# A change to a kernel

A Trainium2 kernel in raw Bass. Each change is traced through the code before it is run; then its result is given, and at the end why.

## The inputs

The reference program's inputs, by name, type and shape:

~~~text
L0_attn_hidden_states: float32 [8, 256, 256]
L0_attn_Wq: float32 [192, 256]
L0_attn_Wk: float32 [192, 256]
L0_attn_Wv: float32 [384, 256]
L0_attn_Wb: float32 [6, 256]
L0_attn_Wa: float32 [6, 256]
L0_attn_A_log: float32 [6]
L0_attn_dt_bias: float32 [6]
L0_attn_conv_wq: float32 [192, 4]
L0_attn_conv_wk: float32 [192, 4]
L0_attn_conv_wv: float32 [384, 4]
L0_attn_Wg: float32 [384, 256]
L0_attn_norm_w: float32 [64]
L0_attn_Wo: float32 [256, 384]
L0_ffn_weight: float32 [256, 256]
L0_ffn_rram_variation: float32 [256, 256]
~~~

## The kernel

This version passes the check below. Parts that the changes do not touch are left out, as marked.

~~~python
from contextlib import ExitStack
import concourse.bass as bass
from concourse import mybir
ALU = mybir.AluOpType
ACT = mybir.ActivationFunctionType
AX = mybir.AxisListType
F32 = mybir.dt.float32
I32 = mybir.dt.int32
BF16 = mybir.dt.bfloat16
P = 128
B, T, HID = 8, 256, 256
H, DK, DV, TAPS = 6, 32, 64, 4
CH = 32
NC = T // CH
PAIRS = B // 2
G3 = 3
U = G3 * NC
TOK = 2 * T
TT = TOK // P
KT = HID // P
CONV_TILES, GATE_TILES = 6, 3
VTILE_LO, VTILE_HI, VTILE_B = 3, 4, 5
HALF = CH // 2
CONV_DEPTH = 4
SLOT = [(j + CONV_DEPTH - 1) % CONV_DEPTH for j in range(CONV_TILES)]
UH = U // 2
AHEAD = 4
WB, MB = 5, 8
EPS_K = 1e-6
EPS_O = 1e-5 * DK
EPS_LN = 1e-5
TH_X, TH_W, SC_W = 0.33, 0.2, 0.6
RSQRT_MAGIC = 0x5F3759DF
C_QUARTER, C_REP, C_TRI, C_STRICT, C_ONES, C_IDENT = 0, 4, 132, 260, 388, 516
C_UPPER, C_ROWA, C_ROWB, C_LESS_B, C_NEG, C_EYE, C_END = 644, 676, 677, 678, 679, 711, 743
class OwnResults:
    def __init__(self, eng, sem):
        self.eng, self.sem, self.n = eng, sem, 0
    def counted(self, instruction):
        self.n += 1
        instruction.then_inc(self.sem, 1)
        return self.n
    def until(self, n):
        self.eng.wait_ge(self.sem, n)
    def __call__(self, instruction):
        self.until(self.counted(instruction))
def program(nc, x, x_t, w_proj, w_conv, w_ab, a_log, dt_bias, norm_w, w_out, w_ffn, w_rram, consts, out):
    ctx = ExitStack()
    with ctx:
        def sb(name, shape, dt=F32):
            return ctx.enter_context(nc.sbuf_tensor(name, shape, dt))
        def pb(name, shape, dt=F32):
            return ctx.enter_context(nc.psum_tensor(name, shape, dt))
        def sem(name):
            return ctx.enter_context(nc.semaphore(name))
        def view(flat, start, *sizes, dt=F32):
            n = 1
            for size in sizes:
                n *= size
            words = n if dt == F32 else n // 2
            v = flat[:, start:start + words]
            if dt != F32:
                v = v.bitcast(dt)
            names = "abcde"[:len(sizes)]
            return v.rearrange(f"p ({' '.join(names)}) -> p {' '.join(names)}",
                               **dict(zip(names[1:], sizes[1:])))
        cst = sb("cst", [P, C_END])
# ... lines 68 to 129 left out
        r_all = sb("r_all", [P, U + TT])
# ... lines 131 to 133 left out
        (v_o, v_n), (r_o, r_n), (t_o, t_n) = ((t[:, 0:U], t[:, U:]) for t in (v_all, r_all, t_all))
        o_ch = sb("o_ch", [P, GATE_TILES, TOK])
        hid = view(hid_buf, 0, TT, HID)
        x1 = view(x1_buf, 0, TT, HID)
        res = sb("res", [P, TT, HID])
# ... lines 139 to 141 left out
        stats = sb("stats", [P, TT, 6])
        mv = sb("mv", [P, TT, 2])
        shift = sb("shift", [P, TT])
        y_out = hid
        UF = U // 2
# ... lines 147 to 158 left out
        y_bank = (pc, po)
# ... lines 160 to 163 left out
        ld_const, ld_conv, ld_x0, ld_x, ld_wproj, ld_wrest, ld_small, ld_wout, ld_res, hid_moved = (
            sem(n) for n in ("ld_const", "ld_conv", "ld_x0", "ld_x", "ld_wproj", "ld_wrest", "ld_small",
                             "ld_wout", "ld_res", "hid_moved"))
        zeroed, vec_own, act_own, ffn_ready = (sem(n) for n in ("zeroed", "vec_own", "act_own", "ffn_ready"))
        proj_done, tile_out, silu_done, kc_part, on_scaled = (
            sem(n) for n in ("proj_done", "tile_out", "silu_done", "kc_part", "on_scaled"))
        conv_done = [sem(f"conv_done{j}") for j in range(CONV_TILES)]
        ab_done, abt_abs, soft_done, alog_exp, rep_in, rep_done, g_in, beta_in, cum_done, par_done = (
            sem(n) for n in ("ab_done", "abt_abs", "soft_done", "alog_exp", "rep_in",
                             "rep_done", "g_in", "beta_in", "cum_done", "par_done"))
        kq_tok_done, sq_done, gm_done, dexp_mm, dexp_done, dt_done, c2_done = (
            sem(n) for n in ("kq_tok_done", "sq_done", "gm_done", "dexp_mm", "dexp_done",
                             "dt_done", "c2_done"))
        v_tok_done, kc_done, qe_done, kg_done, ga_mm, at_done, x_done, x12_done = (
            sem(n) for n in ("v_tok_done", "kc_done", "qe_done", "kg_done", "ga_mm", "at_done",
                             "x_done", "x12_done"))
        x16_done, p_mm, p_done, merge_mm, tt_done = (
            sem(n) for n in ("x16_done", "p_mm", "p_done", "merge_mm", "tt_done"))
        wu_mm, wu_out, mq_mm, mq_in, decay_in, s_mm, s_done, o_mm, o_out = (
            sem(n) for n in ("wu_mm", "wu_out", "mq_mm", "mq_in", "decay_in", "s_mm", "s_done", "o_mm", "o_out"))
        gate_mm, gate_done = (sem(n) for n in ("gate_mm", "gate_done"))
        osq_done, on_done, og_done, y_mm, y_in, xq_done, xqt_mm, xqt_done, ffn_mm, ffn_in, out_done = (
            sem(n) for n in ("osq_done", "on_done", "og_done", "y_mm", "y_in", "xq_done", "xqt_mm",
                             "xqt_done", "ffn_mm", "ffn_in", "out_done"))
        norm_ready, normed = (sem(n) for n in ("norm_ready", "normed"))
        end_x, end_gated, end_y, end_ternary = (
            sem(n) for n in ("end_x", "end_gated", "end_y", "end_ternary"))
        end_turned, end_moved, end_ffn, end_out, end_stored = (
            sem(n) for n in ("end_turned", "end_moved", "end_ffn", "end_out", "end_stored"))
        N_SMALL = 4
        block = ctx.enter_context(nc.Block())
        def after(eng, semaphore, count, k, per_pair):
            eng.wait_ge(semaphore, k * per_pair + count)
        def spread(kind, n):
            moves = []
            for q in range(4):
                rows = slice(32 * q, 32 * q + 32)
                src = fr[rows, 1 + n, 0:n_tiles // 2 * 8 * H].rearrange(
                    "p (k b n h c) -> p k b n h c", k=2, b=2, n=2, c=4)
                dst = par[rows, kind, :].rearrange("p (k g n c) -> p k g n c", k=PAIRS, g=G3, n=2)
                for kp in range(2):
                    moves.append((dst[:, 2 * n + kp, 0:2, :, :].rearrange("p g n c -> p (g n) c"),
                                  src[:, kp, :, :, kind * H + q, :].rearrange("p b n c -> p (b n) c")))
                moves.append((dst[:, 2 * n:2 * n + 2, 2, :, :], src[:, :, q // 2, :, kind * H + 4 + q % 2, :]))
            return moves
        def first(k):
            return k == 0
        def last(k):
            return k == PAIRS - 1
        @block.sync
        def _(sp):
            sp.dma_start(wproj[:, :, 0:P], w_proj.rearrange("k p n -> p k n")[:, :, 0:P]).then_inc(ld_wproj, 16)
            sp.dma_start(xt[:, :, 0:TOK], x_t.rearrange("k p n -> p k n")[:, :, 0:TOK]).then_inc(ld_x0, 16)
            sp.dma_start(wproj[:, :, P:], w_proj.rearrange("k p n -> p k n")[:, :, P:]).then_inc(ld_wrest, 16)
            sp.dma_start(wab[:, :, :], w_ab.rearrange("k p n -> p k n")).then_inc(ld_small, 16)
            sp.dma_start(nw[:, :], norm_w).then_inc(ld_small, 16)
            sp.dma_start(alog[:, :], a_log.to_broadcast([P, H])).then_inc(ld_small, 16)
            sp.dma_start(dtb[:, :], dt_bias.to_broadcast([P, H])).then_inc(ld_small, 16)
            sp.dma_start(xt[:, :, TOK:], x_t.rearrange("k p n -> p k n")[:, :, TOK:]).then_inc(ld_x, 16)
            sp.dma_start(wf[:, :, :], w_ffn.rearrange("k p n -> p k n")).then_inc(hid_moved, 16)
            sp.dma_start(wr[:, :, :], w_rram.rearrange("k p n -> p k n")).then_inc(hid_moved, 16)
            sp.dma_start(wout[:, :, :], w_out.rearrange("k p n -> p k n")).then_inc(ld_wout, 16)
            x_pairs = x.rearrange("(q b) t c -> q (b t) c", b=2)
            out_pairs = out.rearrange("(q b) t c -> q (b t) c", b=2)
            def load_residual(k):
                if not first(k):
                    after(sp, y_in, 0, k, 2)
                sp.dma_start(res[:, :, :], x_pairs[k, :, :].rearrange(
                    "(n p) c -> p n c", p=P)).then_inc(ld_res, 16)
            def store(k):
                for n in range(2):
                    after(sp, out_done, n + 1, k, 2)
                    sp.dma_start(out_pairs[k, n * T:(n + 1) * T, :].rearrange(
                        "(n p) c -> p n c", p=P), y_out[:, 2 * n:2 * n + 2, :]).then_inc(hid_moved, 16)
            load_residual(0)
            for k in range(1, PAIRS - 1):
                load_residual(k)
                store(k - 1)
            sp.wait_ge(tt_done, PAIRS)
            sp.dma_start(end_x1.rearrange("p b s c -> p (b s) c"), x_pairs[PAIRS - 1, :, :].rearrange(
                "(n p) c -> p n c", p=P)).then_inc(end_x, 16)
            out_last = out_pairs[PAIRS - 1, :, :].rearrange("(b s p) c -> p b s c", b=2, s=2)
            store(PAIRS - 2)
            for s in range(2):
                sp.wait_ge(end_out, 2 * (s + 1))
                sp.dma_start(out_last[:, :, s, :], end_hid[:, :, s, :]).then_inc(end_stored, 16)
            sp.wait_ge(hid_moved, 16 * 2 * PAIRS)
            sp.wait_ge(end_stored, 32)
        @block.tensor
        def _(pe):
            def by_head(out, stationary, moving, **flags):
                for h in range(4):
                    rows = slice(32 * h, 32 * h + 32)
                    mm = pe.matmul(out[rows], stationary[rows], moving[rows], **flags)
                return mm
            def project(k, j):
                if not first(k):
                    if j < 2:
                        after(pe, dexp_done, 0, k, 1)
                if not (first(k) and j < 2):
                    after(pe, tile_out, j - 1, k, CONV_TILES)
                for t in range(KT):
                    mm = pe.matmul(pj[:, j % 2, :], wproj[:, t, j * P:(j + 1) * P],
                                   xt[:, t, k * TOK:(k + 1) * TOK], start=(t == 0), stop=(t == KT - 1))
                mm.then_inc(proj_done, 1)
            def gates(k, j):
                if j < 2 and not last(k):
                    after(pe, tile_out, CONV_TILES, k + 1, CONV_TILES)
                if j == 2:
                    after(pe, gate_done, 1, k, GATE_TILES)
                for t in range(KT):
                    w = CONV_TILES + j
                    mm = pe.matmul(pj[:, j % 2, :], wproj[:, t, w * P:(w + 1) * P],
                                   xt[:, t, k * TOK:(k + 1) * TOK], start=(t == 0), stop=(t == KT - 1))
                mm.then_inc(gate_mm, 1)
# ... lines 279 to 293 left out
            def chunk_products(k, g):
                if g == 0 or first(k):
                    after(pe, silu_done, 3, k, CONV_TILES)
                if not first(k):
                    after(pe, mq_in, g + 1, k - 1, 3)
                    if g == 2:
                        after(pe, o_out, NC // 2, k - 1, NC // 2)
                for c in range(NC):
                    mm = by_head(fr[:, g, c * 2 * CH:(c + 1) * 2 * CH], kq[:, g, 0, c * CH:(c + 1) * CH],
                                 kq[:, g, :, c * CH:(c + 1) * CH], start=True, stop=True)
                mm.then_inc(ga_mm, 1)
            def merge(k):
                after(pe, x12_done, 1, k, 1)
                after(pe, x16_done, 1, k, 2)
                after(pe, at_done, 1, k, 1)
                for u in range(U):
                    mm = by_head(fr[:, 2, u * HALF:(u + 1) * HALF], x12[:, u, :], x16_t[:, u, :],
                                 start=True, stop=True)
                mm.then_inc(p_mm, 1)
            def merge_second(k):
                after(pe, x16_done, 2, k, 2)
                after(pe, p_done, 1, k, 1)
                if not first(k):
                    after(pe, xqt_done, 0, k, 1)
                for u in range(U):
                    mm = by_head(pg[:, u * HALF:(u + 1) * HALF], p_sb[:, u, :], x16[:, u, :],
                                 start=True, stop=True)
                mm.then_inc(merge_mm, 1)
            def solved(k, b):
                if b == 0:
                    after(pe, tt_done, 1, k, 1)
                    after(pe, kc_done, 1, k, 1)
                    after(pe, v_tok_done, 1, k, 1)
                    if not first(k):
                        after(pe, y_in, 0, k, 2)
                if b == 2 and not first(k):
                    after(pe, ffn_in, 0, k, 2)
                for n in range(b * WB, min(U, (b + 1) * WB)):
                    c, g, i = n // G3, n % G3, n - b * WB
                    mm = by_head(wu_bank[b][:, i * 96:(i + 1) * 96], t_t[:, g * NC + c, :], kr[:, c, g, :],
                                 start=True, stop=True)
                mm.then_inc(wu_mm, 1)
            def transitions(k, b):
                after(pe, wu_out, 3 + b, k, 5)
                if b == 0:
                    after(pe, kg_done, 1, k, 1)
                    after(pe, at_done, 1, k, 1)
                for n in range(b * MB, (b + 1) * MB):
                    i = n - b * MB
                    mm = by_head(fr[:, b, i * 64:(i + 1) * 64], wu[:, n, 0:DK], kga[:, k % 2, n // G3, n % G3, :],
                                 start=True, stop=True)
                mm.then_inc(mq_mm, 1)
            def new_state(k, c):
                if c < 2:
                    after(pe, wu_out, c + 1, k, 5)
                    after(pe, kg_done, 1, k, 1)
                for g in range(G3):
                    mm = by_head(s_bank[c % 2][:, g * DV:(g + 1) * DV], kga[:, k % 2, c, g, 0:DK],
                                 wu[:, c * G3 + g, DK:], start=(g == 0), stop=(c == 0), skip_group_check=True)
                if c == 0:
                    mm.then_inc(s_mm, 1)
            def carried_state(k, c):
                after(pe, s_done, c, k, NC - 1)
                after(pe, mq_in, min(3, (c * G3 + 2) // MB + 1), k, 3)
                if c == NC - 1:
                    return
                for g in range(G3):
                    mm = by_head(s_bank[c % 2][:, g * DV:(g + 1) * DV], mq[:, c * G3 + g, 0:DK],
                                 s_sb[:, c % 2, g * DV:(g + 1) * DV], start=False, stop=True, skip_group_check=True)
                mm.then_inc(s_mm, 1)
            def heads_out(k, c):
# ... lines 365 to 371 left out
                    after(pe, o_out, c // 2 - 1, k, NC // 2)
                for g in range(G3):
                    mm = by_head(bank[:, at + g * DV:at + (g + 1) * DV], kga[:, k % 2, c, g, DK:],
                                 wu[:, c * G3 + g, DK:], start=(c % 2 == 0 and g == 0), stop=(c == 0),
                                 skip_group_check=True)
                if c > 0:
                    for g in range(G3):
                        mm = by_head(bank[:, at + g * DV:at + (g + 1) * DV], mq[:, c * G3 + g, DK:],
                                     s_sb[:, c % 2, g * DV:(g + 1) * DV], start=False, stop=True,
                                     skip_group_check=True)
                if c % 2:
                    mm.then_inc(o_mm, 1)
            def project_out(k, part):
                if part == 0:
                    after(pe, og_done, GATE_TILES, k, GATE_TILES)
                for n in range(2 * part, 2 * part + 2):
                    for j in range(GATE_TILES):
                        mm = pe.matmul(y_bank[part][:, (n % 2) * HID:(n % 2 + 1) * HID],
                                       o_ch[:, j, n * P:(n + 1) * P], wout[:, j, :],
                                       start=(j == 0), stop=(j == GATE_TILES - 1))
                    if n % 2:
                        mm.then_inc(y_mm, 1)
            def feed_forward(k):
                after(pe, xq_done, 1, k, 1)
                after(pe, gate_done, GATE_TILES, k, GATE_TILES)
                for n in range(TT):
                    for t in range(KT):
                        mm = pe.transpose(pg[:, :].bitcast(BF16)[:, (n * KT + t) * P:(n * KT + t + 1) * P],
                                          xq[:, n, t * P:(t + 1) * P], identb[:, :])
                mm.then_inc(xqt_mm, 1)
            def feed_forward_products(k, part):
                if part == 0:
                    after(pe, xqt_done, 1, k, 1)
                    if not last(k):
                        after(pe, at_done, 1, k + 1, 1)
                for n in range(2 * part, 2 * part + 2):
                    for t in range(KT):
                        for w in range(3):
# ... lines 410 to 412 left out
                    if n % 2:
                        mm.then_inc(ffn_mm, 1)
            def end_project_out(s):
                pe.wait_ge(end_gated, GATE_TILES * (s + 1))
                for b in range(2):
                    for j in range(GATE_TILES):
                        mm = pe.matmul(y_bank[s][:, b * HID:(b + 1) * HID],
                                       o_ch[:, j, b * T + s * P:b * T + (s + 1) * P], wout[:, j, :],
                                       start=(j == 0), stop=(j == GATE_TILES - 1))
                mm.then_inc(end_y, 1)
            def end_transposes(s):
                pe.wait_ge(end_ternary, s + 1)
                for b in range(2):
                    for t in range(KT):
                        mm = pe.transpose(turn_bank[s].bitcast(BF16)[:, (b * KT + t) * P:(b * KT + t + 1) * P],
                                          end_xq[:, b, s, t * P:(t + 1) * P], identb[:, :])
                mm.then_inc(end_turned, 1)
            def end_feed_forward(s):
                pe.wait_ge(end_moved, s + 1)
                for b in range(2):
                    for t in range(KT):
                        for w in range(3):
                            mm = pe.matmul(fr[:, s, b * HID:(b + 1) * HID],
                                           end_xq_t[:, s, (b * KT + t) * P:(b * KT + t + 1) * P],
                                           wsplit[:, w, t, :], start=(t == 0 and w == 0),
                                           stop=(t == KT - 1 and w == 2))
                mm.then_inc(end_ffn, 1)
            def turn(k, front):
# ... lines 441 to 452 left out
                for c in range(1, NC):
                    carried_state(k, c)
                    if c < NC - 2:
                        new_state(k, c + 1)
                    heads_out(k, c)
                    at = c - 4 if front else c - 1
                    if 0 <= at < GATE_TILES:
                        gates(k, at)
                if front:
                    exponents(k + 1)
                    for g in range(G3):
                        chunk_products(k + 1, g)
                    if not last(k + 1):
                        project(k + 2, 0)
                        project(k + 2, 1)
                    project_out(k, 0)
                    project_out(k, 1)
                    if not last(k + 1):
                        project(k + 2, 2)
                    feed_forward(k)
                    feed_forward_products(k, 0)
                    feed_forward_products(k, 1)
                    merge(k + 1)
                    if not last(k + 1):
                        project(k + 2, 3)
            pe.wait_ge(ld_wproj, 16)
            pe.wait_ge(ld_x0, 16)
            project(0, 0)
# ... lines 481 to 522 left out
        def _(act):
            act.dma_start(wconv[:, :, :], w_conv.rearrange("j p m -> p j m")).then_inc(ld_conv, 16)
            act.dma_start(cst[:, :], consts).then_inc(ld_const, 16)
            def tile_out_of_psum(k, j):
                after(act, proj_done, j + 1, k, CONV_TILES)
                if not first(k) or j >= CONV_DEPTH:
                    after(act, silu_done, j + 1 - CONV_DEPTH if j >= CONV_DEPTH else 0, k, CONV_TILES)
                bank = pj[:, j % 2, :].rearrange("p (b t) -> p b t", b=2)
                act.activation(raw[:, SLOT[j], :, TAPS - 1:], bank, ACT.Copy)
                act.activation(conv[:, SLOT[j], :, :], bank, ACT.Identity,
                               scale=wconv[:, j, TAPS - 1:TAPS]).then_inc(tile_out, 1)
            def silu(k, j):
                after(act, conv_done[j], 1, k, 1)
# ... lines 536 to 542 left out
                A, N = slice(0, 64), slice(64, P)
# ... lines 544 to 558 left out
            def exp_d(k):
                after(act, dexp_mm, 1, k, 1)
                for n in range(2):
                    e = act.activation(dexp[:, n * UH:(n + 1) * UH, :].rearrange("p u t -> p (u t)"),
                                       pj[:, n, 0:UH * CH], ACT.Exp)
                e.then_inc(dexp_done, 1)
            def square(k):
                after(act, kq_tok_done, 1, k, 1)
                if not first(k):
                    after(act, og_done, 0, k - 1, GATE_TILES)
                act.activation(sq_tok[:, :, :, :, :].rearrange("p g k c d -> p (g k c d)"),
                               kq_tok[:, :, :, :, :].rearrange("p g k c d -> p (g k c d)"),
                               ACT.Square).then_inc(sq_done, 1)
            def upper_right(k):
                after(act, x_done, 1, k, 1)
                if not first(k):
                    after(act, p_mm, 0, k, 1)
                act.activation(x12[:, :, HALF:CH], x_m[:, :, HALF:CH], ACT.Identity,
                               scale=cst[:, C_ROWA:C_ROWA + 1]).then_inc(x12_done, 1)
            def merge_out(k):
                if not first(k):
                    after(act, merge_mm, 0, k, 1)
                after(act, p_mm, 1, k, 1)
                act.activation(p_sb[:, :, 0:HALF], fr[:, 2, 0:U * HALF].rearrange("p (u t) -> p u t", u=U),
                               ACT.Copy).then_inc(p_done, 1)
            def solved_out(k, b):
                after(act, wu_mm, b + 1, k, 5)
                n = min(U, (b + 1) * WB) - b * WB
                act.activation(wu[:, b * WB:b * WB + n, :].rearrange("p u x -> p (u x)"), wu_bank[b][:, 0:n * 96],
                               ACT.Copy).then_inc(wu_out, 1)
            def state_out(k, c):
                after(act, s_mm, c + 1, k, NC - 1)
                act.activation(s_sb[:, (c + 1) % 2, :], s_bank[c % 2][:, 0:G3 * DV], ACT.Copy).then_inc(s_done, 1)
            def heads_out(k, n):
                after(act, o_mm, n + 1, k, NC // 2)
                if n == 0 and not first(k):
                    after(act, on_done, 0, k, 1)
                act.activation(o_all[:, :, 2 * n:2 * n + 2, :].rearrange("p g c v -> p c g v"),
                               o_bank[n % 2][:, 0:2 * G3 * DV].rearrange("p (c g v) -> p c g v", c=2, g=G3),
                               ACT.Copy).then_inc(o_out, 1)
            def heads_square(k, n):
                after(act, o_out, n + 1, k, NC // 2)
                if n == 0 and not first(k):
                    after(act, on_scaled, 0, k, 1)
                act.activation(o_sq[:, :, 2 * n:2 * n + 2, :], o_all[:, :, 2 * n:2 * n + 2, :],
                               ACT.Square).then_inc(osq_done, 1)
            def gate_silu(k, j):
                after(act, gate_mm, j + 1, k, GATE_TILES)
                if j == 0:
                    if not first(k):
                        after(act, og_done, 0, k, GATE_TILES)
                    if not last(k):
                        after(act, c2_done, 1, k + 1, 1)
                act.activation(gate[:, j, :], pj[:, j % 2, :], ACT.Silu).then_inc(gate_done, 1)
            def normalize(k, n):
                after(act, norm_ready, n + 1, k, 2)
                dst = (x1, y_out)[n]
                for i in range(TT):
                    e = act.activation(dst[:, i, :], hid[:, i, :], ACT.Identity, scale=r_n[:, i:i + 1],
                                       bias=shift[:, i:i + 1])
                    if n and i % 2:
                        e.then_inc(out_done, 1)
                if not n:
                    e.then_inc(normed, 1)
            def end_move(s):
                act.wait_ge(end_turned, s + 1)
                act.activation(end_xq_t[:, s, :], turn_bank[s].bitcast(BF16)[:, 0:2 * KT * P],
                               ACT.Copy).then_inc(end_moved, 1)
            def ternary_out(k):
                after(act, xqt_mm, 1, k, 1)
                act.activation(xq_t.rearrange("p n t q -> p (n t q)"),
                               pg[:, :].bitcast(BF16), ACT.Copy).then_inc(xqt_done, 1)
            def turn(k, front):
                merge_out(k)
                if front and not first(k):
                    tile_out_of_psum(k + 1, 3)
                if front:
# ... lines 636 to 691 left out
            act.activation(abt[:, :, 0:H], abt[:, :, 0:H], ACT.Ln, bias=1.0).then_inc(soft_done, 1)
            act.activation(abt[:, :, H:2 * H], ab[:, :, H:2 * H], ACT.Tanh, scale=0.5).then_inc(soft_done, 1)
            act.wait_ge(rep_done, 1)
            for dst, src in spread(1, 1):
                act.activation(dst, src, ACT.Copy).then_inc(beta_in, 1)
            act.wait_ge(g_in, 12)
            for dst, src in spread(1, 0):
                act.activation(dst, src, ACT.Copy).then_inc(beta_in, 1)
            square(0)
            act.wait_ge(cum_done, 1)
# ... lines 702 to 713 left out
        def _(pool):
# ... lines 715 to 719 left out
            def units(v):
                return v.unsqueeze(2).to_broadcast([P, U, CH])
            def g_masked(k):
                if first(k):
                    pool.wait_ge(g_in, 24)
                else:
                    after(pool, silu_done, 3, k, CONV_TILES)
                    after(pool, dt_done, 0, k, 1)
                pool.tensor_tensor(gm[:, :, :], units(par[:, 0, k * U:(k + 1) * U]), upper, ALU.mult).then_inc(gm_done, 1)
            pool.wait_ge(ld_const, 16)
            pool.tensor_copy(identb[:, :], cst[:, C_IDENT:C_IDENT + P]).then_inc(ffn_ready, 1)
            pool.tensor_copy(negb[:, :], cst[:, C_NEG:C_NEG + CH]).then_inc(ffn_ready, 1)
            for k in range(PAIRS):
                g_masked(k)
        @block.vector
        def _(dve):
            own = OwnResults(dve, vec_own)
            def rsqrt_estimate(y, v, t):
                own(dve.tensor_scalar(t.bitcast(I32), v.bitcast(I32), 1, None, ALU.logical_shift_right))
                own(dve.tensor_scalar(y.bitcast(I32), t.bitcast(I32), -1, RSQRT_MAGIC, ALU.mult, ALU.add))
            def rsqrt_newton(y, v, t):
                own(dve.tensor_tensor(t, y, y, ALU.mult))
                own(dve.scalar_tensor_tensor(out=t, in0=t, scalar=-0.5, in1=v, op0=ALU.mult, op1=ALU.mult))
                own(dve.scalar_tensor_tensor(out=y, in0=t, scalar=1.5, in1=y, op0=ALU.add, op1=ALU.mult))
            def rsqrt_cubic(y, v, t):
                own(dve.tensor_tensor(t, y, y, ALU.mult))
                own(dve.tensor_tensor(t, t, v, ALU.mult))
                own(dve.scalar_tensor_tensor(out=t, in0=t, scalar=-10.0 / 3.0, in1=t, op0=ALU.add, op1=ALU.mult))
                own(dve.tensor_scalar(t, t, 0.375, 1.875, ALU.mult, ALU.add))
                own(dve.tensor_tensor(y, t, y, ALU.mult))
            def rsqrt(y, v, t):
                rsqrt_estimate(y, v, t)
                for _ in range(3):
                    rsqrt_newton(y, v, t)
            def conv_taps(k, j):
                after(dve, tile_out, j + 1, k, CONV_TILES)
                for m in range(TAPS - 1):
                    d = SLOT[j]
                    e = dve.scalar_tensor_tensor(out=conv[:, d, :, :], in0=raw[:, d, :, m:m + T],
                                                 scalar=wconv[:, j, m:m + 1], in1=conv[:, d, :, :],
                                                 op0=ALU.mult, op1=ALU.add)
                    if m < TAPS - 2:
                        own(e)
                    else:
                        e.then_inc(conv_done[j], 1)
            def kq_to_tokens(k):
                after(dve, silu_done, 3, k, CONV_TILES)
                if not first(k):
                    after(dve, ffn_mm, 0, k - 1, 2)
                dve.transpose(kq_tok[:, :, :, :, :].rearrange("p g k c d -> p (g k c d)"),
                              kq[:, :, :, :].rearrange("p g k t -> p (g k t)")).then_inc(kq_tok_done, 1)
            def v_to_tokens(k):
                after(dve, silu_done, CONV_TILES, k, CONV_TILES)
                if not first(k):
                    after(dve, wu_mm, 0, k, 5)
                for h in range(2):
                    e = dve.transpose(kr[:, :, :, DK + 32 * h:DK + 32 * h + 32].rearrange("p c g v -> p g c v"),
                                      v_ch[:, :, h, :].rearrange("p g (c t) -> p g c t", c=NC))
                e.then_inc(v_tok_done, 1)
            def pair_row(i, k):
                return par[:, i, k * U:(k + 1) * U]
# ... lines 781 to 799 left out
            def by_group(v):
                return v.rearrange("p c g d -> p g c d")
            def scaled_operands(k):
                def rows(v):
                    return v.rearrange("p (g c) -> p g c", g=G3).unsqueeze(3).to_broadcast([P, G3, NC, DK])
# ... lines 805 to 816 left out
            def chunk_matrices(k):
                after(dve, dexp_done, 1, k, 1)
                dve.tensor_tensor(dt_m[:, :, :], dexp[:, :, :], c2[:, :].unsqueeze(2).to_broadcast([P, U, CH]),
                                  ALU.mult).then_inc(dt_done, 1)
                after(dve, dt_done, 1, k, 1)
                after(dve, ga_mm, G3, k, G3)
                if not first(k):
                    after(dve, x12_done, 0, k, 1)
                prod = fr[:, :, :].rearrange("p g (c k t) -> p g c k t", c=NC, k=2)
                chunks = dt_m[:, :, :].rearrange("p (g c) t -> p g c t", g=G3)
                dve.tensor_tensor(x_m.rearrange("p (g c) t -> p g c t", g=G3), prod[:, :, :, 0, :], chunks,
                                  ALU.mult).then_inc(x_done, 1)
                dve.tensor_tensor(by_group(kga[:, k % 2, :, :, DK:]), prod[:, :, :, 1, :], chunks,
                                  ALU.mult).then_inc(at_done, 1)
                after(dve, x_done, 1, k, 1)
                own(dve.scalar_tensor_tensor(out=l16[:, :, 0:U].rearrange("p t u -> p u t"), in0=x_m[:, :, HALF:CH],
                                             scalar=cst[:, C_LESS_B:C_LESS_B + 1], in1=x_m[:, :, 0:HALF],
                                             op0=ALU.mult, op1=ALU.subtract))
                after(dve, qe_done, 1, k, 1)
                own(dve.transpose(columns[:, :, :, :].rearrange("p c h i -> p (c h i)"),
                                  l16[:, :, :].rearrange("p t u -> p (t u)")))
                own(dve.memset(diagonal, 1.0))
# ... lines 839 to 841 left out
            def substitute(j):
                rows = HALF - 1 - j
                grid = [P, rows, 2, j]
                step = prod16[:, 0:2 * j * rows].rearrange("p (c h i) -> p c h i", c=rows, h=2)
                right = columns[:, j + 1:HALF, :, 0:j]
                own(dve.tensor_tensor(step, columns[:, j:j + 1, :, 0:j].to_broadcast(grid),
                                      columns[:, j + 1:HALF, :, j:j + 1].to_broadcast(grid), ALU.mult))
                own(dve.tensor_tensor(right, right, step, ALU.add))
            def inverse_to_rows(k):
                if not first(k):
                    after(dve, merge_mm, 0, k, 1)
                dve.transpose(x16_t[:, :, :].rearrange("p u i -> p i u"),
                              columns[:, :, :, :].rearrange("p c h i -> p i h c")).then_inc(x16_done, 1)
                dve.transpose(x16[:, :, :].rearrange("p u c -> p c u"),
                              columns[:, :, :, :].rearrange("p c h i -> p c (h i)")).then_inc(x16_done, 1)
            def inverse(k):
                def scale(v):
                    return v.unsqueeze(2).to_broadcast([P, U, HALF])
                after(dve, x16_done, 2, k, 2)
# ... lines 861 to 865 left out
                own(dve.scalar_tensor_tensor(out=right, in0=x16[:, 0:U, :], scalar=cst[:, C_ROWB:C_ROWB + 1],
                                             in1=pg[:, 0:U * HALF].rearrange("p (u t) -> p u t", u=U),
                                             op0=ALU.mult, op1=ALU.subtract))
                dve.tensor_tensor(right, right, scale(norm[:, :]), ALU.mult).then_inc(tt_done, 1)
            def transition_sum(k, b):
                after(dve, mq_mm, b + 1, k, 3)
                after(dve, qe_done, 1, k, 1)
                after(dve, decay_in, 1, k, 1)
                units = slice(b * MB, (b + 1) * MB)
                dve.tensor_tensor(mq[:, units, :].rearrange("p u x -> p (u x)"), fr[:, b, :],
                                  ad[:, :, :, :].rearrange("p c g x -> p (c g) x")[:, units, :].rearrange(
                                      "p u x -> p (u x)"), ALU.add).then_inc(mq_in, 1)
            def head_eps(k):
                dve.tensor_scalar(eps_o[:, :, :], ss[:, :, 1, :], EPS_O, EPS_O * EPS_K, ALU.mult, ALU.add)
            def head_norm(k):
# ... lines 881 to 890 left out
                if not first(k):
                    after(dve, y_mm, 0, k, 2)
                for h in range(2):
                    own(dve.transpose(
                        o_ch[:, h, :].rearrange("p (c t) -> p c t", t=CH),
                        o_all[:, 0:2, :, h * 32:(h + 1) * 32].rearrange("p g c v -> p (g c) v")))
                for h in range(2):
                    for b in range(2):
                        e = dve.transpose(
                            o_ch[64 * h:64 * h + 64, 2, b * T:(b + 1) * T].rearrange("p (c t) -> p c t", t=CH),
                            o_all[64 * b:64 * b + 64, 2, :, h * 32:(h + 1) * 32])
                e.then_inc(on_done, 1)
            def gated(k):
                after(dve, on_done, 1, k, 1)
                after(dve, gate_done, GATE_TILES, k, GATE_TILES)
                for j in range(GATE_TILES):
                    dve.scalar_tensor_tensor(out=o_ch[:, j, :], in0=o_ch[:, j, :], scalar=nw[:, j:j + 1],
                                             in1=gate[:, j, :], op0=ALU.mult, op1=ALU.mult).then_inc(og_done, 1)
            def moments(src):
                for n in range(TT):
                    read = own.counted(dve.bn_stats(stats[:, n, :], src[:, n, :]))
                own.until(read)
                for n in range(TT):
                    read = own.counted(dve.bn_aggr(mv[:, n, :], stats[:, n, :]))
                own.until(read)
                own(dve.tensor_scalar(v_n, mv[:, :, 1], EPS_LN, None, ALU.add))
            def shifts():
                dve.scalar_tensor_tensor(out=shift[:, :], in0=mv[:, :, 0], scalar=-1.0, in1=r_n, op0=ALU.mult,
                                         op1=ALU.mult).then_inc(norm_ready, 1)
            def attention_sum(k, n):
                if n == 0:
                    dve.wait_ge(ld_res, (k + 1) * 16)
                    after(dve, hid_moved, 32, k, 32)
                after(dve, y_mm, n + 1, k, 2)
                dve.tensor_tensor(hid[:, 2 * n:2 * n + 2, :].rearrange("p n c -> p (n c)"), y_bank[n][:, :],
                                  res[:, 2 * n:2 * n + 2, :].rearrange("p n c -> p (n c)"),
                                  ALU.add).then_inc(y_in, 1)
            def first_norm(k):
                after(dve, y_in, 2, k, 2)
                moments(hid)
                rsqrt(r_n, v_n, t_n)
                shifts()
            def ternary(k):
                after(dve, normed, 1, k, 1)
                if not last(k):
                    after(dve, kg_done, 1, k + 1, 1)
                own(dve.tensor_scalar(pos[:, :, :], x1[:, :, :], TH_X, None, ALU.is_gt))
                dve.scalar_tensor_tensor(out=xq[:, :, :], in0=x1[:, :, :], scalar=-TH_X, in1=pos[:, :, :],
                                         op0=ALU.is_lt, op1=ALU.subtract).then_inc(xq_done, 1)
            def feed_forward_sum(k):
                for n in range(2):
                    after(dve, ffn_mm, n + 1, k, 2)
                    dve.tensor_tensor(hid[:, 2 * n:2 * n + 2, :].rearrange("p n c -> p (n c)"), fr[:, n, :],
                                      x1[:, 2 * n:2 * n + 2, :].rearrange("p n c -> p (n c)"),
                                      ALU.add).then_inc(ffn_in, 1)
            head_v, head_r = ([a[:, UF:U], a[:, 0:UF]] for a in (v_all, r_all))
            def end_head_sums(s):
                chunks = slice(s * NC // 2, (s + 1) * NC // 2)
                m = m_o[:, 0:UF].rearrange("p (g c) -> p g c", g=G3)
                after(dve, osq_done, (s + 1) * NC // 4, PAIRS - 1, NC // 2)
                own(dve.tensor_reduce(m, o_sq[:, :, chunks, :], AX.X, ALU.add))
                own(dve.scalar_tensor_tensor(out=head_v[s].rearrange("p (g c) -> p g c", g=G3), in0=m,
                                             scalar=1.0 / DV, in1=eps_o[:, :, chunks], op0=ALU.mult, op1=ALU.add))
            def end_head_scale(s):
                part = o_all[:, :, s * NC // 2:(s + 1) * NC // 2, :]
                factor = head_r[s].rearrange("p (g c) -> p g c", g=G3).unsqueeze(3)
                own(dve.tensor_tensor(part, part, factor.to_broadcast([P, G3, NC // 2, DV]), ALU.mult))
            def end_to_channels(s):
                chunks = slice(s * NC // 2, (s + 1) * NC // 2)
                dve.wait_ge(y_mm, 2 * (PAIRS - 1))
                for h in range(2):
                    for b in range(2):
                        cols = slice(b * T + s * P, b * T + (s + 1) * P)
                        own.counted(dve.transpose(o_ch[:, h, cols].rearrange("p (c t) -> p c t", t=CH),
                                                  o_all[:, b, chunks, h * 32:(h + 1) * 32]))
                        e = own.counted(dve.transpose(
                            o_ch[64 * h:64 * h + 64, 2, cols].rearrange("p (c t) -> p c t", t=CH),
                            o_all[64 * b:64 * b + 64, 2, chunks, h * 32:(h + 1) * 32]))
                own.until(e)
            def end_gate(s):
                dve.wait_ge(gate_done, GATE_TILES * PAIRS)
                for j in range(GATE_TILES):
                    o_half, g_half = (a[:, j, :].rearrange("p (b s t) -> p b s t", b=2, s=2)[:, :, s, :]
                                      for a in (o_ch, gate))
                    dve.scalar_tensor_tensor(out=o_half, in0=o_half, scalar=nw[:, j:j + 1], in1=g_half,
                                             op0=ALU.mult, op1=ALU.mult).then_inc(end_gated, 1)
            def end_factors(s):
                for b in range(2):
                    e = own.counted(dve.bn_stats(stats[:, b, :], end_hid[:, b, s, :]))
                own.until(e)
                for b in range(2):
                    e = own.counted(dve.bn_aggr(mv[:, b, :], stats[:, b, :]))
                own.until(e)
                own(dve.tensor_scalar(v_n[:, 0:2], mv[:, 0:2, 1], EPS_LN, None, ALU.add))
                rsqrt(r_n[:, 0:2], v_n[:, 0:2], t_n[:, 0:2])
# ... lines 986 to 999 left out
            def end_second_norm(s):
                dve.wait_ge(end_ffn, s + 1)
                own(dve.tensor_tensor(end_hid[:, :, s, :], fr[:, s, :].rearrange("p (b c) -> p b c", b=2),
                                      end_x1[:, :, s, :], ALU.add))
                end_factors(s)
                for b in range(2):
                    dve.tensor_scalar(end_hid[:, b, s, :], end_hid[:, b, s, :], mv[:, b, 0:1], r_n[:, b:b + 1],
                                      ALU.subtract, ALU.mult).then_inc(end_out, 1)
            def turn(k, front):
# ... lines 1009 to 1023 left out
                if not front:
                    return
                conv_taps(k + 1, 4)
                conv_taps(k + 1, 5)
                factors(k + 1, not first(k))
                scaled_operands(k + 1)
                v_to_tokens(k + 1)
                head_norm(k)
                gated(k)
                chunk_matrices(k + 1)
                for j in range(1, 7):
                    substitute(j)
                attention_sum(k, 0)
                attention_sum(k, 1)
                first_norm(k)
                for j in range(7, 10):
                    substitute(j)
                ternary(k)
                for j in range(10, HALF - 1):
                    substitute(j)
                inverse_to_rows(k + 1)
                feed_forward_sum(k)
                after(dve, ffn_in, 2, k, 2)
                moments(hid)
            dve.wait_ge(ld_conv, 16)
            for j in (0, 1):
                conv_taps(0, j)
            for j in range(2, CONV_TILES):
                conv_taps(0, j)
            dve.wait_ge(ld_small, 16 * N_SMALL)
            dve.wait_ge(ab_done, 1)
            own(dve.tensor_copy(ab[:, :, :].rearrange("p n h -> p (n h)"), fr[:, 0, 0:B * T // P * 2 * H]))
            z = ab[:, :, 0:H]
            own(dve.tensor_tensor(z, z, dtb[:, :].unsqueeze(1).to_broadcast([P, B * T // P, H]), ALU.add))
            own(dve.tensor_scalar(abt[:, :, H:], z, -1.0, None, ALU.mult))
            dve.tensor_tensor(abt[:, :, 0:H], z, abt[:, :, H:], ALU.min).then_inc(abt_abs, 1)
            kq_to_tokens(0)
            dve.wait_ge(soft_done, 2)
            dve.wait_ge(alog_exp, 1)
            own(dve.scalar_tensor_tensor(out=z, in0=z, scalar=0.0, in1=abt[:, :, 0:H], op0=ALU.max, op1=ALU.add))
            own(dve.scalar_tensor_tensor(out=z, in0=z, scalar=-1.0,
                                         in1=alog[:, :].unsqueeze(1).to_broadcast([P, B * T // P, H]),
# ... lines 1066 to 1073 left out
            for dst, src in spread(0, 0):
                dve.tensor_copy(dst, src).then_inc(g_in, 1)
            dve.wait_ge(beta_in, 12)
            for dst, src in spread(0, 1):
                dve.tensor_copy(dst, src).then_inc(g_in, 1)
            v_to_tokens(0)
            dve.wait_ge(par_done, 3)
# ... lines 1081 to 1088 left out
            inverse_to_rows(0)
            dve.wait_ge(hid_moved, 32)
            own(dve.tensor_scalar(wtmp[:, :, :], wf[:, :, :], TH_W, SC_W, ALU.is_gt, ALU.mult))
            own(dve.tensor_scalar(wf[:, :, :], wf[:, :, :], -TH_W, -SC_W, ALU.is_lt, ALU.mult))
# ... lines 1093 to 1101 left out
            for s in range(2):
# ... lines 1103 to 1106 left out
                end_gate(s)
            dve.wait_ge(out_done, 2 * (PAIRS - 1))
            end_first_norm(0)
            end_first_norm(1)
# ... lines 1111 to 1131 left out
def kernel(L0_attn_hidden_states, L0_attn_Wq, L0_attn_Wk, L0_attn_Wv, L0_attn_Wb, L0_attn_Wa, L0_attn_A_log,
# ... lines 1133 to 1137 left out
    def whole(a):
        return np.ascontiguousarray(np.asarray(a))
# ... lines 1140 to 1144 left out
    def tiles(q, k, v):
        q, k, v = np.asarray(q), np.asarray(k), np.asarray(v)
        return np.concatenate([q[a_rows], k[a_rows], q[b_rows], k[b_rows], v[v_rows]])
# ... lines 1148 to 1164 left out
    aps = {name: nc.dram_tensor(name, a.shape, mybir.dt.from_np(a.dtype), kind="ExternalInput").ap()
           for name, a in arrays.items()}
    out = nc.dram_tensor("out", (B, T, HID), F32, kind="ExternalOutput").ap()
# ... lines 1168 to 1170 left out
~~~

## The check

Each version is built for the chip and then run in the instruction-level simulator with its race detector on. The run must end, and the outputs must be finite and agree with the reference within bounds. A version can fail by a data race, a semaphore race, a deadlock, NaN or inf, wrong values, a read of memory that it has not written, or a refusal by the build. The simulator fills memory that was never written with NaN and refuses most reads of bytes that still belong to an earlier tile. The race detector takes semaphore waits and drains, with what follows from them, as order. Queue order serves between TensorE's matmuls and transposes, except in the row-tile case below; on another engine it does not order a compute instruction's write after an earlier compute instruction's read, whatever the distance. It also counts as data races, when nothing orders them, two engines on one PSUM bank and 32-partition quadrant, reads included; two matmuls from different row tiles of one tiling mode into one bank and quadrant; and two Pool instructions in which different Q7 cores both read or both write the same 16 partitions, the cores being counted from each operand's start partition. A wait on an engine's compute instruction covers its earlier compute instructions. Most reads of SBUF or PSUM bytes last written under another tensor's name are refused, padding included.

## Change 1, to the kernel above

~~~diff
--- before.py
+++ after.py
@@ -182,8 +182,8 @@
         wu_mm, wu_out, mq_mm, mq_in, decay_in, s_mm, s_done, o_mm, o_out = (
             sem(n) for n in ("wu_mm", "wu_out", "mq_mm", "mq_in", "decay_in", "s_mm", "s_done", "o_mm", "o_out"))
         gate_mm, gate_done = (sem(n) for n in ("gate_mm", "gate_done"))
-        osq_done, on_done, og_done, y_mm, y_in, xq_done, xqt_mm, xqt_done, ffn_mm, ffn_in, out_done = (
-            sem(n) for n in ("osq_done", "on_done", "og_done", "y_mm", "y_in", "xq_done", "xqt_mm",
+        osq_done, on_done, og_done, y_mm, xq_done, xqt_mm, xqt_done, ffn_mm, ffn_in, out_done = (
+            sem(n) for n in ("osq_done", "on_done", "og_done", "y_mm", "xq_done", "xqt_mm",
                              "xqt_done", "ffn_mm", "ffn_in", "out_done"))
         norm_ready, normed = (sem(n) for n in ("norm_ready", "normed"))
         end_x, end_gated, end_y, end_ternary = (
@@ -227,7 +227,7 @@
             out_pairs = out.rearrange("(q b) t c -> q (b t) c", b=2)
             def load_residual(k):
                 if not first(k):
-                    after(sp, y_in, 0, k, 2)
+                    after(sp, y_mm, 0, k, 2)
                 sp.dma_start(res[:, :, :], x_pairs[k, :, :].rearrange(
                     "(n p) c -> p n c", p=P)).then_inc(ld_res, 16)
             def store(k):
@@ -325,7 +325,7 @@
                     after(pe, kc_done, 1, k, 1)
                     after(pe, v_tok_done, 1, k, 1)
                     if not first(k):
-                        after(pe, y_in, 0, k, 2)
+                        after(pe, normed, 0, k, 1)
                 if b == 2 and not first(k):
                     after(pe, ffn_in, 0, k, 2)
                 for n in range(b * WB, min(U, (b + 1) * WB)):
@@ -381,6 +381,12 @@
                                      skip_group_check=True)
                 if c % 2:
                     mm.then_inc(o_mm, 1)
+            def residual(k):
+                pe.wait_ge(ld_res, (k + 1) * 16)
+                for part in range(2):
+                    pe.matmul(y_bank[part][:, :], cst[:, C_IDENT:C_IDENT + P],
+                              res[:, 2 * part:2 * part + 2, :].rearrange("p n c -> p (n c)"),
+                              start=True, stop=False, skip_group_check=True)
             def project_out(k, part):
                 if part == 0:
                     after(pe, og_done, GATE_TILES, k, GATE_TILES)
@@ -388,7 +394,8 @@
                     for j in range(GATE_TILES):
                         mm = pe.matmul(y_bank[part][:, (n % 2) * HID:(n % 2 + 1) * HID],
                                        o_ch[:, j, n * P:(n + 1) * P], wout[:, j, :],
-                                       start=(j == 0), stop=(j == GATE_TILES - 1))
+                                       start=False, stop=(j == GATE_TILES - 1),
+                                       skip_group_check=True)
                     if n % 2:
                         mm.then_inc(y_mm, 1)
             def feed_forward(k):
@@ -465,6 +472,7 @@
                     if not last(k + 1):
                         project(k + 2, 0)
                         project(k + 2, 1)
+                    residual(k)
                     project_out(k, 0)
                     project_out(k, 1)
                     if not last(k + 1):
@@ -612,9 +620,10 @@
                 act.activation(gate[:, j, :], pj[:, j % 2, :], ACT.Silu).then_inc(gate_done, 1)
             def normalize(k, n):
                 after(act, norm_ready, n + 1, k, 2)
-                dst = (x1, y_out)[n]
                 for i in range(TT):
-                    e = act.activation(dst[:, i, :], hid[:, i, :], ACT.Identity, scale=r_n[:, i:i + 1],
+                    dst = (x1, y_out)[n]
+                    src = hid[:, i, :] if n else y_bank[i // 2][:, (i % 2) * HID:(i % 2 + 1) * HID]
+                    e = act.activation(dst[:, i, :], src, ACT.Identity, scale=r_n[:, i:i + 1],
                                        bias=shift[:, i:i + 1])
                     if n and i % 2:
                         e.then_inc(out_done, 1)
@@ -906,28 +915,28 @@
                 for j in range(GATE_TILES):
                     dve.scalar_tensor_tensor(out=o_ch[:, j, :], in0=o_ch[:, j, :], scalar=nw[:, j:j + 1],
                                              in1=gate[:, j, :], op0=ALU.mult, op1=ALU.mult).then_inc(og_done, 1)
-            def moments(src):
-                for n in range(TT):
-                    read = own.counted(dve.bn_stats(stats[:, n, :], src[:, n, :]))
+            def aggregate(read):
                 own.until(read)
                 for n in range(TT):
                     read = own.counted(dve.bn_aggr(mv[:, n, :], stats[:, n, :]))
                 own.until(read)
                 own(dve.tensor_scalar(v_n, mv[:, :, 1], EPS_LN, None, ALU.add))
+            def second_moments(k):
+                after(dve, ffn_in, 2, k, 2)
+                for n in range(TT):
+                    read = own.counted(dve.bn_stats(stats[:, n, :], hid[:, n, :]))
+                aggregate(read)
             def shifts():
                 dve.scalar_tensor_tensor(out=shift[:, :], in0=mv[:, :, 0], scalar=-1.0, in1=r_n, op0=ALU.mult,
                                          op1=ALU.mult).then_inc(norm_ready, 1)
-            def attention_sum(k, n):
-                if n == 0:
-                    dve.wait_ge(ld_res, (k + 1) * 16)
-                    after(dve, hid_moved, 32, k, 32)
-                after(dve, y_mm, n + 1, k, 2)
-                dve.tensor_tensor(hid[:, 2 * n:2 * n + 2, :].rearrange("p n c -> p (n c)"), y_bank[n][:, :],
-                                  res[:, 2 * n:2 * n + 2, :].rearrange("p n c -> p (n c)"),
-                                  ALU.add).then_inc(y_in, 1)
             def first_norm(k):
-                after(dve, y_in, 2, k, 2)
-                moments(hid)
+                for n in range(TT):
+                    after(dve, y_mm, n // 2 + 1, k, 2)
+                    read = own.counted(dve.bn_stats(stats[:, n, :],
+                                                    y_bank[n // 2][:, (n % 2) * HID:(n % 2 + 1) * HID]))
+                aggregate(read)
+                if not first(k):
+                    after(dve, out_done, 0, k, 2)
                 rsqrt(r_n, v_n, t_n)
                 shifts()
             def ternary(k):
@@ -938,6 +947,7 @@
                 dve.scalar_tensor_tensor(out=xq[:, :, :], in0=x1[:, :, :], scalar=-TH_X, in1=pos[:, :, :],
                                          op0=ALU.is_lt, op1=ALU.subtract).then_inc(xq_done, 1)
             def feed_forward_sum(k):
+                after(dve, hid_moved, 32, k, 32)
                 for n in range(2):
                     after(dve, ffn_mm, n + 1, k, 2)
                     dve.tensor_tensor(hid[:, 2 * n:2 * n + 2, :].rearrange("p n c -> p (n c)"), fr[:, n, :],
@@ -1033,8 +1043,6 @@
                 chunk_matrices(k + 1)
                 for j in range(1, 7):
                     substitute(j)
-                attention_sum(k, 0)
-                attention_sum(k, 1)
                 first_norm(k)
                 for j in range(7, 10):
                     substitute(j)
@@ -1043,8 +1051,7 @@
                     substitute(j)
                 inverse_to_rows(k + 1)
                 feed_forward_sum(k)
-                after(dve, ffn_in, 2, k, 2)
-                moments(hid)
+                second_moments(k)
             dve.wait_ge(ld_conv, 16)
             for j in (0, 1):
                 conv_taps(0, j)
~~~

### Trace

1. Hunks in order.
 - Semaphore `y_in` is removed.
 - SP `load_residual` now waits on `y_mm` at 2k.
 - PE `solved(k, 0)` now waits on `normed` at k.
 - New `residual(k)`: PE reads `cst` and `res`, and writes both `y_bank` (pc, po).
 - `project_out`: every matmul has `start=False`.
 - PE `turn` calls `residual(k)` before `project_out(k, 0)`.
 - ACT `normalize(k, 0)` reads `y_bank` instead of `hid`.
 - DVE: `moments` is split into `aggregate` and `second_moments`; `attention_sum` is removed; `first_norm` runs `bn_stats` on `y_bank` and waits on `out_done` at 2k before `rsqrt`.
 - `feed_forward_sum` takes over the `hid_moved` wait.
 - `turn` drops the two `attention_sum` calls and uses `second_moments`.

2. Arithmetic. The old value was `y_bank + res`. Now an identity matmul (`C_IDENT`, the block that `identb` is copied from) places `res` in the bank, and three matmuls per half add to it. `start=True` over 512 columns clears and then sets the has_written bits of one whole bank. The PSUM page of the Trainium skill says a later matmul without that flag adds where the bit is set, so halves 0:256 and 256:512 both add. No later start clears the bank before `normalize`: the old second half's start is gone too. Output is 128 x 512 fp32, exactly one 2 KiB bank, and the moving size of 512 is legal. Summation order changes only rounding.

3. Operands. `res` and `cst` are both F32 in SBUF. `bn_stats` takes one PSUM tensor input of 256 fp32 columns and writes `stats` in SBUF. ACT reads PSUM with its scale and bias pointers in SBUF. The engine rules allow all of these. The group flags pass `skip_group_check=True`, the form `new_state` uses with start on g == 0 only.

4. Does `residual(k)` start too early, now that it precedes the `og_done` wait? The members of `s_bank`, `o_bank` and `wu_bank` lie in omitted lines, so each is assumed to hold pc or po.
 - State banks: `carried_state(k, NC - 1)` waits `s_done` at 7 per pair, so all seven `state_out` reads have ended.
 - Solved banks: `transitions` waits `wu_out` at 3, 4 and 5, if called for b = 0..2; five covers all.
 - Output banks: `chunk_products(k + 1, 2)` waits `o_out` at 4(k+1), because k+1 is never first. All four ACT `heads_out` reads have ended.
 These waits precede `residual` in PE order, and they also mean the row-tiled `by_head` matmuls have completed, so the row-tile clause is met. The body of `exponents` is left out; its printed consumer `exp_d` reads `pj`.

5. `res` before the first read and before reuse. `residual(0)` waits `ld_res` at 16, `residual(1)` at 32, `residual(2)` at 48. `load_residual(1)` waits `y_mm >= 2`: the second increment follows both residual matmuls on PE, and matmuls complete in order. `load_residual(2)` waits for 4. Each load begins only after PE has passed the previous `ld_res` wait, so no two loads can mix their increments. DVE no longer reads `res`.

6. Can PE hang on `ld_res`? SP runs load 0, load 1, store 0, load 2, store 1. Load 2 sits behind store 0, which needs `out_done` = 2 from `normalize(0, 1)`. Its moments are taken at the end of DVE's turn 0, and its remaining steps are in omitted lines. The old `attention_sum(1, 0)` needed store 0 in turn 1, hence store 0 cannot depend on anything after that point; `residual(2)` comes a turn later. `cst` is loaded by ACT under `ld_const`. PE's own wait on it is unprinted, but PE has passed `x12_done` and `xqt` steps whose producers read `cst`: for `residual(0)`, `chunk_matrices(0)` and `inverse` on DVE and `upper_right` on ACT precede `merge(0)` and `solved(0)`. The load is ACT's own DMA, so its completion wait must have been made for those reads; ordering follows through the semaphores.

7. Banks after project_out. `first_norm` waits `y_mm` 2k+1 for n = 0, 1 and 2k+2 for n = 2, 3. While DVE reads pc, PE may still write po, a different bank. ACT reads follow `norm_ready` = 2k+1, which comes after every `bn_stats`. PE's next write is `solved(k+1, 0)`, behind `normed` >= k+1, incremented by the last of four ACT reads. That wait cannot hang: `feed_forward(k)` already waited `xq_done`, and `ternary(k)` waited `normed`. In between, PE writes pj, pg and fr in the printed calls.

8. Does the late `out_done` wait leave a write after read? `aggregate` writes `stats`, `mv` and `v_n` before it. Their readers are DVE instructions, the last being `shifts` of the previous second norm. The `own` waits in `substitute` are on later DVE instructions and cover it. `r_n` and `shift` are read by ACT `normalize(k-1, 1)`; both are written after `out_done >= 2k`, which is the full count of pair k-1 (two increments each). Closed for k = 1 and k = 2; k = 0 has no earlier reader.

9. `hid`. It is now first written in `feed_forward_sum(k)`. For k = 1 the wait is 64: two weight loads plus both halves of store 0. For k = 2 it is 96. Store k cannot contribute early, since it needs `normalize(k, 1)`, which needs that same sum. Store 1 precedes SP's `tt_done` wait, so k = 2 does not block. `second_moments` waits `ffn_in` = 2k+2, as before. Nothing printed reads `hid` between the old sum and the new one; `feed_forward_sum` reads `x1`.

10. `x1`. `normalize(k, 0)` overwrites bytes read by `feed_forward_sum(k-1)`; `norm_ready` is incremented by a later DVE instruction, and the `ffn_in` wait came earlier still. Closed. For `end_x1`, SP waits `tt_done` = 4, after DVE's `y_mm` wait for pair 2, so even an alias with `res` would be ordered.

11. Leftovers. No printed line still names `y_in`, `moments` or `attention_sum`; omitted parts of `turn` and `heads_out` cannot be checked. `end_project_out` keeps its own starts.

12. Weighing. No fault was found. The riskiest new access is `residual(k)` writing pc and po before `og_done`; `after(pe, o_out, NC // 2, k - 1, NC // 2)` in `chunk_products`, with the `s_done` wait, closes it. What is left is risk in unseen bank users. The forecast is a pass.

Verdict before the run: it passes the check (chance of passing: 83 in 100).

### Result

The version passed the check. It also gave the right result on a Trainium2 chip.

## Why change 1 passed

A near version failed with a data race:

~~~text
RaceCondition: Single-core race (core 0)
WRITE(r_all) without proper synchronization with prior op READ(r_all) which is Activation instruction #170, but this WRITE is only synchronized with Activation instructions through #169.
Prior Instruction I-4231 : ACT Activation wait:S[norm_ready]>=2 out=[dt.float32@hid_buf_set:[[1024, 128], [1, 256]]] in=[dt.float32@hid_buf_set:[[1024, 128], [1, 256]], dt.float32@shift_set:[[4, 128], [1, 1]], dt.float32@r_all_set+24:[[28, 128], [1, 1]], 0] func=ActivationFunctionType.Identity 
[cut]
~~~

From that version to this one:

~~~diff
--- before.py
+++ after.py
@@ -936,4 +936,6 @@
                                                     y_bank[n // 2][:, (n % 2) * HID:(n % 2 + 1) * HID]))
                 aggregate(read)
+                if not first(k):
+                    after(dve, out_done, 0, k, 2)
                 rsqrt(r_n, v_n, t_n)
                 shifts()
~~~

The easiest break is `r_n`, the part of `r_all` from column 24 (`U` = 24). `normalize(k - 1, 1)` on ACT reads it as `scale=r_n[:, i:i + 1]`, and DVE's next `rsqrt(r_n, v_n, t_n)` in `first_norm(k)` overwrites it.

The kernel before the change was protected indirectly. `attention_sum(k, 0)` waited `after(dve, hid_moved, 32, k, 32)`, and the store that completes this count, the second half of pair k-1, starts only after `out_done` reaches 2k. The change moves this wait to `feed_forward_sum`, behind `first_norm`. The added `after(dve, out_done, 0, k, 2)` replaces it. Two increments per pair make the target 2k, reached only after the fourth activation of `normalize(k - 1, 1)`.

The near version lacks that line. Its message names reader I-4231: an ACT Identity waiting `norm_ready`>=2, reading `r_all_set+24` and `shift_set`. That fits `normalize(0, 1)` at i = 0. DVE was ordered only through ACT #169, not #170. The writer is cut off; the added wait stands directly before `rsqrt` in `first_norm`, and with it the version passes, which points to that write in `first_norm(1)`.

The deciding rule is the check's: a cross-engine write must be ordered after an earlier read by a semaphore wait, or by what follows from one. The Trainium skill's architecture overview likewise says engines run in parallel unless a semaphore stands between them. The near version on a chip: not run.

The trace in hindsight. The forecast was right. Step 8 decided it: it named `r_n` and `shift`, their reader `normalize(k-1, 1)`, and the count 2k. Step 12 ranked another access, `residual(k)`, as riskiest.

Step 6 is false in "PE has passed `x12_done` and `xqt` steps whose producers read `cst`". Before `residual(0)` no `xqt` step has occurred: `feed_forward(0)` comes later, and `merge_second` waits `xqt_done` only when not first. `ternary_out` reads `pg`, not `cst`. The `x12_done` half stands. Step 8 is also false in "`aggregate` writes `stats`": `aggregate` reads `stats` and writes `mv` and `v_n`, while `stats` is written by the `bn_stats` loop in `first_norm`. That loop too precedes the `out_done` wait, so the step's conclusion holds.

Step 4 assumed bank membership, and steps 6, 8 and 10 relied on unseen parts of `turn` or the start-up code. The pass settles for the simulator that `cst`, the banks and `res` are ordered and the load does not hang; the chip result was also right.

To carry over. When a wait is moved or dropped along with the block it guarded, list every buffer it protected indirectly, here the `r_n` and `shift` that another engine still reads, and check that a wait with the right count precedes the next write to each.
